# A change to a kernel

A Trainium2 kernel in Tile. Each change is traced through the code before it is run; then its result is given, and at the end why.

## The inputs

From the reference program:

~~~python
kernel_name = 'mk_seq_postln_d2_jaxref_r8_07a1cf'
~~~

The reference program's inputs, by name, type and shape:

~~~text
L0_attn_x: float32 [2, 1024, 128]
L0_attn_mask: bool [256, 256]
L0_attn_Wq: float32 [128, 128]
L0_attn_Wk: float32 [128, 128]
L0_attn_Wv: float32 [128, 128]
L0_attn_Wout: float32 [128, 128]
L0_ffn_wqkv: float32 [2, 128, 1536]
L0_ffn_q_scale: float32 [2, 64]
L0_ffn_k_scale: float32 [2, 64]
L0_ffn_wo: float32 [2, 512, 128]
L0_ffn_ln_g: float32 [2, 128]
L0_ffn_ln_b: float32 [2, 128]
L0_ffn_w1: float32 [2, 128, 682]
L0_ffn_b1: float32 [2, 682]
L0_ffn_w2: float32 [2, 341, 128]
L0_ffn_b2: float32 [2, 128]
L1_attn_Wq: float32 [2, 128, 128]
L1_attn_Wk: float32 [128, 128]
L1_attn_Wv: float32 [128, 128]
L1_attn_Wo: float32 [128, 256]
L1_ffn_gate_w: float32 [128, 8]
L1_ffn_fc_w: float32 [8, 128, 512]
L1_ffn_proj_w: float32 [8, 512, 128]
~~~

## The kernel

This version passes the check below. Parts that the changes do not touch are left out, as marked.

~~~python
from contextlib import ExitStack
import concourse.bass as bass
import concourse.tile as tile
from concourse import mybir
from concourse._compat import with_exitstack
F32 = mybir.dt.float32
AF = mybir.ActivationFunctionType
ALU = mybir.AluOpType
AX = mybir.AxisListType
P = 128
B = 2
T = 1024
D = 128
NBLK = 2
NT = 4
EPS = 1e-5
MASKED = -1.0e30
C_ID, C_SH, C_CARRY, C_BAND, C_BAND0, C_CAUSAL, C_REV, C_ONE, C_SEL = (
    0, 128, 256, 384, 512, 640, 768, 776, 777,
)
C_ALL = 777 + 8 * 128
@with_exitstack
def transformer_kernel(ctx: ExitStack, tc: tile.TileContext, a, out):
    nc = tc.nc
    blocks = [(b, hf) for hf in range(NBLK) for b in range(B)]
    cp = ctx.enter_context(tc.tile_pool(name="const", bufs=1))
    xp = ctx.enter_context(tc.tile_pool(name="x", bufs=3))
    sp = ctx.enter_context(tc.tile_pool(name="small", bufs=3))
    psum = {}
    def big(name):
        return psum["b"].tile([P, 1024], F32, tag="big", name=name)
    def acc_bank(name):
        return psum["1"].tile([P, 512], F32, tag="acc", name=name)
    def one_bank(name):
        return psum["1"].tile([P, 512], F32, tag="one", name=name)
    cst = cp.tile([P, C_ALL], F32, name="cst")
    nc.sync.dma_start(cst[:, :C_BAND], a["cst"][:, :C_BAND])
    x = {}
    for b, hf in blocks:
        x[b, hf] = xp.tile([P, NT, D], F32, tag=f"x{b}{hf}", name=f"x0_{b}{hf}")
    for hf in range(NBLK):
# ... lines 42 to 44 left out
    wa = cp.tile([P, 4, D], F32, name="wa")
    for n, w in enumerate(("Wq", "Wk", "Wv", "Wout")):
        nc.scalar.dma_start(wa[:, n, :], a[w])
    for hf in range(NBLK):
# ... lines 49 to 57 left out
    causal = cst[:, C_CAUSAL : C_CAUSAL + P]
    revidx = cst[:, C_REV : C_REV + 8]
    onerow = cst[:, C_ONE : C_ONE + 1]
    neghalf = cp.tile([P, 1], F32, name="neghalf")
    nc.vector.memset(neghalf, -0.5)
    def transpose_tiles(ps, src, n):
        for i in range(n):
            nc.tensor.transpose(ps[:, i * P : (i + 1) * P], src(i), ident)
    def norm_factors(y, n):
        st = sp.tile([P, n, 6], F32, tag="ln_st", name="ln_st")
        mv = sp.tile([P, n, 2], F32, tag="ln_mv", name="ln_mv")
        rs = sp.tile([P, n], F32, tag="ln_rs", name="ln_rs")
        for i in range(n):
            nc.vector.bn_stats(st[:, i, :], y[:, i, :])
        for i in range(n):
            nc.vector.bn_aggr(mv[:, i, :], st[:, i, :])
        nc.gpsimd.tensor_scalar_add(rs, mv[:, :, 1], EPS)
        nc.gpsimd.tensor_tensor(rs, rs, neghalf.to_broadcast([P, n]), ALU.pow)
        return mv, rs
    def norm_apply(o, y, factors, n):
        mv, rs = factors
        for i in range(n):
            nc.vector.tensor_scalar(
                o[:, i, :], y[:, i, :], mv[:, i, 0:1], rs[:, i : i + 1], ALU.subtract, ALU.mult
            )
    def layernorm(o, y, n):
        norm_apply(o, y, norm_factors(y, n), n)
    AHEAD = 7
    def first_attention(pool, pool2, psm):
        def ring(name):
            return psm.tile([P, 512], F32, tag="ring", bufs=7, name=name)
        def acc_tile(name):
            return psm.tile([P, 512], F32, tag="aa", bufs=1, name=name)
        UNITS, LATE = 16, 16 + AHEAD
        vps, kts = [], []
        for n in range(3):
            kt = pool.tile([P, T], F32, name=f"kTb{n}")
# ... lines 95 to 97 left out
        for n in range(4):
            qm = pool.tile([P, 512], F32, name=f"qm{n}")
            nc.vector.memset(qm, 0.0)
            qms.append(qm)
        for b in range(B):
            vp = pool.tile([P, 8, 16, 32], F32, name=f"vp{b}")
            nc.gpsimd.memset(vp, 1.0)
            vps.append(vp)
        xTs, zs, alls, qs = {}, {}, {}, {}
        def heads(tile):
            return tile.rearrange("(h r) t -> h r t", r=32)
        def prepare_x(b, hf):
            if hf == 0:
                xTs[b] = pool2.tile([P, T], F32, tag="xT", name=f"xT{b}", bufs=1)
                zs[b] = pool2.tile([P, 8, D], F32, tag="z", name=f"z{b}", bufs=1)
                alls[b] = [
                    pool.tile([P, T], F32, tag=f"all{n}", name=f"all{n}{b}") for n in range(2)
                ]
            ps = ring("ps_xT")
            transpose_tiles(ps, lambda i: x[b, hf][:, i, :], 4)
            part = xTs[b][:, hf * 512 : (hf + 1) * 512]
            (nc.vector.tensor_copy if hf else nc.scalar.copy)(part, ps)
        def project(b, hf, n):
            ps = ring("ps_qk")
            part = slice(hf * 512, (hf + 1) * 512)
            nc.tensor.matmul(ps, wa[:, n, :], xTs[b][:, part], start=True, stop=True)
            if n == 0:
                nc.scalar.activation(alls[b][n][:, part], ps, AF.Copy, scale=8.0 ** -0.5)
            else:
                nc.vector.tensor_copy(alls[b][n][:, part], ps)
        def spread(u):
# ... lines 129 to 137 left out
            for hf, q in enumerate((qa, qb)):
                qs[2 * u + hf] = pool2.tile([P, 512], F32, tag="q", name=f"q{u}{hf}", bufs=5)
                nc.gpsimd.tensor_copy(qs[2 * u + hf], q)
        def prepare_values(b, hf):
            ps = ring("ps_v")
            for i in range(4):
                t = hf * 4 + i
                nc.tensor.matmul(
                    ps[:, i * P : (i + 1) * P], xTs[b][:, t * P : (t + 1) * P], wa[:, 2, :],
                    start=True, stop=True,
                )
            nc.vector.tensor_copy(
                vps[b][:, hf * 4 : hf * 4 + 4, :, 0:8].rearrange("p t h d -> p (t h) d"),
                ps.rearrange("p (n d) -> p n d", d=8),
            )
        mxs, nms = {}, {}
        def max_score(m, h, j):
            q, k = qms[m % 4], kts[m // 2 % 3]
            if h == 0 and j == 0:
                mxs[m] = pool2.tile([P, 4, 4, 2], F32, tag="mx", name=f"mx{m}")
            qt, kh, head = h // 4, h // 2 % 2, 2 * (h % 2) + j
            s = ring("s_max")
            nc.tensor.matmul(
                s, q[32 * head : 32 * head + 32, qt * P : (qt + 1) * P],
                k[32 * head : 32 * head + 32, kh * 512 : (kh + 1) * 512],
                start=True, stop=True,
            )
            mx = mxs[m]
            return lambda: nc.vector.reduce_max(mx[:, head, qt, kh : kh + 1], s, axis=AX.X)
        def max_row(m):
            nm = pool2.tile([P, 16], F32, tag="nm", name=f"nm{m}")
            nc.vector.tensor_reduce(
                nm, mxs.pop(m).rearrange("p h t k -> p (h t) k"), AX.X, ALU.max, negate=True
            )
            nms[m] = nm
        def max_shift(m):
            ps = ring("ps_nm")
            nc.tensor.transpose(ps[:16, :P], nms.pop(m), ident)
            row = pool2.tile([16, P], F32, tag="row", name=f"row{m}")
            nc.vector.tensor_copy(row, ps[:16, :P])
            nc.sync.dma_start(
                heads(qs[m])[:, 8:9, :].rearrange("h r (t c) -> h r t c", c=P), row
            )
        prs, accs, avs = {}, {}, {}
        def exp_score(m, h, j):
            q, k = qs[m], kts[m // 2 % 3]
            kt, head = h // 2, 2 * (1 - h % 2) + j
            if h % 2 == 0 and j == 0:
                prs[m, kt] = pool2.tile([P, 4, 512], F32, tag="pr", name="pr", bufs=5)
            s = ring("s_exp")
            nc.tensor.matmul(
                s, k[32 * head : 32 * head + 32, kt * P : (kt + 1) * P],
                q[32 * head : 32 * head + 32, :], start=True, stop=True,
            )
            pr = prs[m, kt]
            return lambda: nc.scalar.activation(pr[:, head, :], s, AF.Exp)
        def values(m, kt):
            b, g = divmod(m // 2, 4)
            if kt == 0:
                accs[m] = acc_tile("av")
            pr = prs.pop((m, kt))
            for h in range(4):
                nc.tensor.matmul(
                    accs[m][32 * h : 32 * h + 32, :], vps[b][:, kt, 4 * g + h, :], pr[:, h, :],
                    start=(kt == 0), stop=(kt == 7),
                )
            if kt == 7:
                avs[m] = pool2.tile([P, 512], F32, tag="av", name="av")
                nc.scalar.copy(avs[m], accs.pop(m))
        def divide(m):
# ... lines 208 to 213 left out
            rd = sp.tile([P, 4, 4], F32, tag="rd", name="rd")
# ... lines 215 to 223 left out
        def finish_z(b, hf):
            if hf == 0:
                zTs[b] = pool2.tile([P, T], F32, tag="xT", name=f"zT{b}", bufs=1)
            ps = ring("ps_zT")
            transpose_tiles(ps, lambda i: zs[b][:, hf * 4 + i, :], 4)
            part = zTs[b][:, hf * 512 : (hf + 1) * 512]
            (nc.vector.tensor_copy if hf else nc.scalar.copy)(part, ps)
        def finish_out(b, hf):
# ... lines 232 to 238 left out
            y = xp.tile([P, NT, D], F32, tag="y", bufs=2, name=f"y{b}{hf}")
# ... lines 240 to 243 left out
            xn = xp.tile([P, NT, D], F32, tag=f"x{b}{hf}", name=f"x1_{b}{hf}")
            layernorm(xn, y, NT)
            x[b, hf] = xn
        also = {}
        def at(step, f, *args):
            also.setdefault(step, []).append((f, args))
        prepares = [(prepare_x, 0), (prepare_x, 1)]
# ... lines 251 to 255 left out
        for hf in range(2):
# ... lines 257 to 268 left out
        for hf in range(2):
            prepare_values(0, hf)
        stream = []
        for t in range(LATE + 16 * UNITS):
            m, h = divmod(t, 16)
            me, he = divmod(t - LATE, 16)
            pair_m = [(t, max_score, m, h, j) for j in range(2)] if m < UNITS else []
            pair_e = [(t, exp_score, me, he, j) for j in range(2)] if 0 <= me < UNITS else []
            stream += pair_m + pair_e if h % 2 == 0 else pair_e + pair_m
        LAG = 2
        due = [(LATE + 16 * m + 2 * kt + 1 + LAG, m, kt) for m in range(UNITS) for kt in range(8)]
        i = 0
        while i < len(stream) or due or also:
            t = stream[i][0] if i < len(stream) else 10 ** 6
            for group in (4, 3):
                part = stream[i : i + group]
                i += len(part)
                for consume in [f(*args) for _, f, *args in part]:
                    consume()
            t = stream[i][0] if i < len(stream) else 10 ** 6
            n_done = 0
            while due and due[0][0] <= t and (n_done == 0 or i >= len(stream)):
                _, m, kt = due.pop(0)
                values(m, kt)
                n_done += 1
                if i >= len(stream) and kt == 7:
                    break
            last = due[0][0] if due else 10 ** 6
            for step in sorted(also):
                if step <= min(t, last):
                    for f, args in also.pop(step):
                        f(*args)
    HID = 341
    CH = [(0, 128), (128, 128), (256, 85)]
    def load_local(pool, layer):
# ... lines 304 to 307 left out
        ):
            w[name] = pool.tile(shape, F32, tag=f"{name}{layer}", name=f"{name}_{layer}")
# ... lines 310 to 328 left out
    def local_layers(pool, pool2, psl, ws, tab):
        def double(name):
            return psl.tile([P, 1024], F32, tag="d", bufs=3, name=name)
        def single(name):
            return psl.tile([P, 512], F32, tag="s", bufs=2, name=name)
        x_in = dict(x)
        tabls = []
        for layer in range(2):
            tabl = tab if layer else pool.tile([P, 8, 2, 2, 64], F32, name="tabl0")
# ... lines 338 to 344 left out
        for n in range(5):
            v = pool.tile([P, 8, 65], F32, name=f"vb{n}")
            nc.gpsimd.memset(v[:, :, 64:65], 1.0)
            vbufs.append(v)
        for n in range(5):
            vhbufs.append(pool.tile([P, 8, 65], F32, name=f"vh{n}"))
        N = 32
        tiles = [(layer, b, t) for layer in range(2) for t in range(8) for b in range(B)]
        hTs, x1s, lasts, st = {}, {}, {}, [{} for _ in range(N)]
        def head(layer, b, hf):
            xb = x[b, hf]
            hT = pool2.tile([P, 513], F32, tag="hT", name="hT", bufs=4)
            ps = single("ps_hT")
            transpose_tiles(ps, lambda i: xb[:, i, :], NT)
            nc.scalar.copy(hT[0:64, 0:512], ps[0:64, :])
            nc.vector.tensor_copy(hT[64:128, 1:513], ps[64:128, :])
            if hf == 0:
                nc.gpsimd.memset(hT[64:128, 0:1], 0.0)
            else:
                nc.gpsimd.tensor_copy(hT[64:128, 0:1], hTs[layer, b, 0][64:128, 512:513])
            hTs[layer, b, hf] = hT
            x1s[layer, b, hf] = xp.tile([P, NT, D], F32, tag=f"x{b}{hf}", name=f"xl_{b}{hf}")
        ffs = {}
        def ff_shift(layer, b, hf):
# ... lines 369 to 376 left out
            else:
                lasts[layer, b] = pool2.tile([P, 64], F32, tag="last", name="last", bufs=4)
                nc.gpsimd.tensor_copy(lasts[layer, b], x1[:, 3, 64:128])
            h = pool2.tile([P, NT, D], F32, tag="h", name="h")
# ... lines 381 to 383 left out
        def ff_norm(layer, b, hf):
            f, w = ffs[layer, b, hf], ws[layer]
            norm_apply(f["h"], f["h"], f["ln"], NT)
            ps = single("ps_hn")
            transpose_tiles(ps, lambda i: f["h"][:, i, :], NT)
            hnT = pool2.tile([P, 512], F32, tag="hnT", name="hnT")
            nc.scalar.activation(hnT, ps, AF.Identity, scale=w["lng"], bias=w["lnb"])
            xb2 = pool2.tile([P, NT, D], F32, tag="xb2", name="xb2", bufs=2)
            nc.gpsimd.tensor_add(xb2, x1s[layer, b, hf], w["b2"].unsqueeze(1).to_broadcast([P, NT, D]))
            f["hnT"], f["xb2"], f["mts"] = hnT, xb2, []
        def ff_in(layer, b, hf, c):
# ... lines 395 to 402 left out
            gl = pool2.tile([P, 512], F32, tag="gl", name="gl", bufs=1)
            nc.scalar.activation(gl[:m], ps[:m, 512:], AF.Gelu, bias=w["b1"][:m, 1, c : c + 1])
            mt = pool2.tile([P, 512], F32, tag=f"mt{c}", name=f"mt{c}", bufs=1)
# ... lines 406 to 409 left out
        def ff_out(layer, b, hf):
            f, w = ffs.pop((layer, b, hf)), ws[layer]
            ps = single("ps_w2")
            for i in range(NT):
                for c, (c0, m) in enumerate(CH):
                    nc.tensor.matmul(
                        ps[:, i * P : (i + 1) * P], f["mts"][c][:m, i * P : (i + 1) * P],
                        w["w2"][:m, c, :], start=(c == 0), stop=(c == 2),
                    )
            x2 = xp.tile([P, NT, D], F32, tag=f"x{b}{hf}", name=f"xf_{b}{hf}")
            nc.vector.tensor_add(x2, ps.rearrange("p (t d) -> p t d", d=D), f["xb2"])
            x[b, hf] = x2
        def last_norm(b, hf):
            y = xp.tile([P, NT, D], F32, tag="y", bufs=2, name=f"yl{b}{hf}")
            nc.gpsimd.tensor_add(y, x[b, hf], x_in[b, hf])
            xn = xp.tile([P, NT, D], F32, tag=f"x{b}{hf}", name=f"x2_{b}{hf}")
            layernorm(xn, y, NT)
            x[b, hf] = xn
        def project(n):
            layer, b, t = tiles[n]
            s, w = st[n], ws[layer]
            s["hT"] = hTs[layer, b, t // NT][:, t % NT * P : (t % NT + 1) * P]
            ps = double("ps_qk2")
            for k in (1, 0):
                nc.tensor.matmul(
                    ps[:, k * 512 : (k + 1) * 512], s["hT"], w["wqkv"][:, k * 512 : (k + 1) * 512],
                    start=True, stop=True,
                )
            s["raw"] = pool2.tile([P, 1024], F32, tag="raw", name="raw", bufs=2)
            s["t1"] = pool2.tile([P, 2, 8, 64], F32, tag="t1", name="t1", bufs=3)
            for k in (1, 0):
                nc.scalar.copy(s["raw"][:, k * 512 : (k + 1) * 512], ps[:, k * 512 : (k + 1) * 512])
            for k in (1, 0):
                nc.vector.tensor_mul(
                    s["t1"][:, k], ps[:, k * 512 : (k + 1) * 512].rearrange("p (h d) -> p h d", d=64),
                    tabls[layer][:, t, 0, k, :].unsqueeze(1).to_broadcast([P, 8, 64]),
                )
            s["sq"] = pool2.tile([P, 1024], F32, tag="sq", name="sq", bufs=1)
            nc.scalar.activation(s["sq"], s["raw"], AF.Square)
            s["t2"] = pool2.tile([P, 2, 8, 64], F32, tag="t2", name="t2", bufs=2)
            raw4 = s["raw"].rearrange("p (n h d) -> p n h d", n=2, d=64)
            for lo, hi in ((0, 32), (32, 0)):
                nc.gpsimd.tensor_mul(
                    s["t2"][:, :, :, lo : lo + 32],
                    raw4[:, :, :, hi : hi + 32],
                    tabls[layer][:, t, 1, :, lo : lo + 32].unsqueeze(2).to_broadcast([P, 2, 8, 32]),
                )
        def project_v(n):
            layer, b, t = tiles[n]
            s = st[n]
            ps = single("ps_v2")
            nc.tensor.matmul(ps, s["hT"], ws[layer]["wqkv"][:, 1024:1536], start=True, stop=True)
            s["v"], s["vh"] = vbufs[n % 5], vhbufs[n % 5]
            s["v_ps"] = ps
        def keep_v(n):
            layer, b, t = tiles[n]
            s = st[n]
            nc.scalar.copy(s["v"][:, :, 0:64], s.pop("v_ps").rearrange("p (h d) -> p h d", d=64))
            if t:
                nc.sync.dma_start(s["vh"][0:64], st[n - 2]["v"][64:128])
            else:
                nc.gpsimd.memset(s["vh"][0:64], 0.0)
            nc.sync.dma_start(s["vh"][64:128], s["v"][0:64])
        def rotate(n):
            s = st[n]
            rn = s["rn"] = pool2.tile([P, 16], F32, tag="rn", name="rn", bufs=4)
            nc.vector.reduce_sum(rn, s.pop("sq").rearrange("p (h d) -> p h d", d=64), axis=AX.X)
            nc.gpsimd.tensor_scalar_max(rn, rn, 1e-24)
            nc.gpsimd.tensor_tensor(rn, rn, neghalf.to_broadcast([P, 16]), ALU.pow)
        def rotate_sum(n):
            s = st[n]
            rot = s["rot"] = s["t1"].rearrange("p n h d -> p (n h d)")
            nc.vector.tensor_add(rot, rot, s.pop("t2").rearrange("p n h d -> p (n h d)"))
        def scale_k(n):
            s = st[n]
            k = s["t1"][:, 1]
            nc.gpsimd.tensor_mul(k, k, s["rn"][:, 8:16].unsqueeze(2).to_broadcast([P, 8, 64]))
        def transpose_qk(n):
            layer, b, t = tiles[n]
            s = st[n]
            ps = double("ps_rot")
            transpose_tiles(ps, lambda j: s["rot"][:, j * P : (j + 1) * P], 8)
            s["qT"] = pool2.tile([P, 4, P], F32, tag="qT2", name="qT2", bufs=1)
            kT = s["kT"] = pool2.tile([P, 4, 192], F32, tag="kT2", name="kT2", bufs=4)
            nc.scalar.copy(kT[:, :, 64:192], ps[:, 512:].rearrange("p (c k) -> p c k", c=4))
            nc.scalar.copy(s["qT"].rearrange("p c q -> p (c q)"), ps[:, :512])
            if t:
                nc.gpsimd.tensor_copy(kT[:, :, 0:64], st[n - 2]["kT"][:, :, 128:192])
            else:
                nc.gpsimd.memset(kT[:, :, 0:64], 0.0)
        def scores(n):
            layer, b, t = tiles[n]
            s = st[n]
            ps = double("ps_sim")
            psv = ps.rearrange("p (r c k) -> p r c k", r=2, k=P)
            for c in range(4):
                for win in range(2):
                    for r in range(2):
                        nc.tensor.matmul(
                            psv[64 * win : 64 * win + 64, r, c, :],
                            s["qT"][64 * r : 64 * r + 64, c, 64 * win : 64 * win + 64],
                            s["kT"][64 * r : 64 * r + 64, c, 64 * win : 64 * win + P],
                            start=True, stop=True,
                        )
            pm = s["pm"] = pool2.tile([P, 8, P], F32, tag="pm", name="pm", bufs=2)
            for r in range(2):
                nc.vector.tensor_add(
                    pm[:, 4 * r : 4 * r + 4, :], psv[:, r],
                    (band0 if t == 0 else band).unsqueeze(1).to_broadcast([P, 4, P]),
                )
            nb = s["nb"] = pool2.tile([P, 8], F32, tag="nb", name="nb", bufs=2)
            nc.vector.tensor_reduce(nb, pm, AX.X, ALU.max)
            nb3 = nb.rearrange("p (r c) -> p r c", r=2)
            nc.vector.scalar_tensor_tensor(
                nb3, nb3, -1.0, s["rn"][:, 0:8].rearrange("p (c r) -> p r c", r=2), ALU.mult, ALU.mult
            )
        def exps(n):
            s = st[n]
            for k in range(8):
                head = 2 * (k % 4) + k // 4
                nc.scalar.activation(
                    s["pm"][:, k, :], s["pm"][:, k, :], AF.Exp,
                    scale=s["rn"][:, head : head + 1], bias=s["nb"][:, k : k + 1],
                )
        def transpose_p(n):
            s = st[n]
            ps = double("ps_pT")
            transpose_tiles(ps, lambda k: s["pm"][:, k, :], 8)
            pT = s["pT"] = pool2.tile([P, 8, P], F32, tag="pT", name="pT", bufs=1)
            nc.scalar.copy(pT.rearrange("p n q -> p (n q)"), ps)
        def outputs(n):
            s = st[n]
            ps = s["po"] = double("ps_o")
            for r in range(2):
                for c in range(4):
                    for win in range(2):
                        nc.tensor.matmul(
                            ps[64 * win : 64 * win + 64, r * 512 + c * 65 : r * 512 + (c + 1) * 65],
                            s["pT"][:, 4 * r + c, 64 * win : 64 * win + 64],
                            s["v" if win else "vh"][:, 2 * c + r, :],
                            start=True, stop=True,
                        )
        def divide(n):
            s = st[n]
            po = s.pop("po").rearrange("p (r x) -> p r x", r=2)[:, :, :260].rearrange(
                "p r (c d) -> p r c d", d=65
            )
            rs = sp.tile([P, 2, 4], F32, tag="rs", name="rs", bufs=4)
            nc.vector.reciprocal(rs, po[:, :, :, 64])
            o = s["o"] = pool2.tile([P, 4, 2, 64], F32, tag="o", name="o", bufs=2)
            nc.vector.tensor_mul(
                o.rearrange("p c r d -> p r c d"), po[:, :, :, 0:64],
                rs.unsqueeze(3).to_broadcast([P, 2, 4, 64]),
            )
        def transpose_o(n):
            s = st[n]
            ps = single("ps_oT")
            transpose_tiles(ps, lambda c: s["o"][:, c].rearrange("p r d -> p (r d)"), 4)
            oT = s["oT"] = pool2.tile([P, 4, P], F32, tag="oT", name="oT", bufs=1)
            nc.scalar.copy(oT.rearrange("p c q -> p (c q)"), ps)
        def add_out(n):
            layer, b, t = tiles[n]
            s = st[n]
            ps = single("ps_wo")
            for c in range(4):
                nc.tensor.matmul(
                    ps[:, :D], s["oT"][:, c, :], ws[layer]["wo"][:, c, :], start=(c == 0), stop=(c == 3)
                )
            s["wo_ps"] = ps
        def add_x(n):
            layer, b, t = tiles[n]
            nc.vector.tensor_add(
                x1s[layer, b, t // NT][:, t % NT, :], st[n].pop("wo_ps")[:, :D],
                x[b, t // NT][:, t % NT, :],
            )
        more = {}
        def at(step, f, *args):
            more.setdefault(step, []).append((f, args))
        for layer in range(2):
# ... lines 589 to 600 left out
        for hf in range(NBLK):
            for b in range(B):
                head(0, b, hf)
        def run(f, n):
            if 0 <= n < N:
                f(n)
        for step in range(N + 9):
            run(scale_k, step - 1)
            run(transpose_qk, step - 2)
            run(transpose_p, step - 3)
            run(project, step)
            run(scores, step - 2)
            run(transpose_o, step - 4)
            run(outputs, step - 3)
            run(exps, step - 2)
            run(rotate, step)
            run(project_v, step)
            run(divide, step - 3)
            run(add_out, step - 4)
            run(rotate_sum, step)
            run(add_x, step - 4)
            run(keep_v, step)
            for f, args in more.pop(step, ()):
                f(*args)
        assert not more
    def second_attention(pool, pool2, wc, woc, cs):
        kTs = {b: pool.tile([P, T], F32, name=f"kTc{b}") for b in range(B)}
        vs = {b: pool.tile([P, 8, D], F32, name=f"vc{b}") for b in range(B)}
        for b, hf in blocks:
            xb = x[b, hf]
            ps = one_bank("ps_xTc")
            transpose_tiles(ps, lambda i: xb[:, i, :], NT)
            xT = pool2.tile([P, 512], F32, tag="xTc", name="xTc")
            nc.scalar.copy(xT, ps)
            y = xp.tile([P, NT, D], F32, tag="y", bufs=2, name=f"yc{b}{hf}")
            for i in range(NT):
                t = hf * NT + i
                ps = big("ps_qkv")
                nc.tensor.matmul(
                    ps[:, :512], xT[:, i * P : (i + 1) * P], wc, start=True, stop=True
                )
                nc.scalar.copy(vs[b][:, t, :], ps[:, 384:512])
                q4 = ps[:, :384].rearrange("p (n s d) -> p n s d", n=3, s=2)
                t1 = pool2.tile([P, 3, 2, 64], F32, tag="t1c", name="t1c")
                t2 = pool2.tile([P, 3, 2, 64], F32, tag="t2c", name="t2c")
                nc.vector.tensor_mul(
                    t1.rearrange("p n s d -> p (n s) d"),
                    q4.rearrange("p n s d -> p (n s) d"),
                    cs[:, t, 0, :].unsqueeze(1).to_broadcast([P, 6, 64]),
                )
                nc.vector.tensor_mul(
                    t2.rearrange("p n s d -> p (n s) d"),
                    q4.rearrange("p n s d -> p (n s) d"),
                    cs[:, t, 1, :].unsqueeze(1).to_broadcast([P, 6, 64]),
                )
                rot = pool2.tile([P, 3, 2, 64], F32, tag="rotc", name="rotc")
                nc.gpsimd.tensor_sub(rot[:, :, 0, :], t1[:, :, 0, :], t2[:, :, 1, :])
                nc.gpsimd.tensor_add(rot[:, :, 1, :], t1[:, :, 1, :], t2[:, :, 0, :])
                ps = one_bank("ps_rotc")
                transpose_tiles(ps, lambda n: rot[:, n].rearrange("p s d -> p (s d)"), 3)
                qT = pool2.tile([P, 2, P], F32, tag="qTc", name="qTc")
                nc.scalar.activation(
                    qT.rearrange("p n q -> p (n q)"), ps[:, :256], AF.Copy, scale=float(D) ** -0.5
                )
                nc.vector.tensor_copy(kTs[b][:, t * P : (t + 1) * P], ps[:, 256:384])
                n_k = (t + 1) * P
                pc = pool2.tile([P, 2, T], F32, tag="pc", name="pc")
                sums = sp.tile([P, 2], F32, tag="sumc", name="sumc")
                nmx = sp.tile([P, 2], F32, tag="nmxc", name="nmxc")
                for n in range(2):
                    ps = big("ps_sc")
                    for k0 in range(0, n_k, 512):
                        k1 = min(k0 + 512, n_k)
                        nc.tensor.matmul(
                            ps[:, k0:k1], qT[:, n, :], kTs[b][:, k0:k1], start=True, stop=True
                        )
                    nc.vector.tensor_add(ps[:, n_k - P : n_k], ps[:, n_k - P : n_k], causal)
                    nc.vector.tensor_reduce(
                        nmx[:, n : n + 1], ps[:, :n_k], AX.X, ALU.max, negate=True
                    )
                    nc.scalar.activation(
                        pc[:, n, :n_k], ps[:, :n_k], AF.Exp,
                        bias=nmx[:, n : n + 1], accum_out=sums[:, n : n + 1],
                    )
                nc.vector.reciprocal(sums, sums)
                pT = pool2.tile([P, 8, 2, P], F32, tag="pTc", name="pTc")
                for k0 in range(0, t + 1, 4):
                    k1 = min(k0 + 4, t + 1)
                    ps = big("ps_pTc")
                    transpose_tiles(
                        ps,
                        lambda j: pc[:, j % 2, (k0 + j // 2) * P : (k0 + j // 2 + 1) * P],
                        2 * (k1 - k0),
                    )
                    copy = nc.scalar.copy if k0 else nc.vector.tensor_copy
                    copy(
                        pT[:, k0:k1].rearrange("p k n q -> p (k n q)"), ps[:, : 256 * (k1 - k0)]
                    )
                ot = acc_bank("ps_oc")
                for kt in range(t + 1):
                    nc.tensor.matmul(
                        ot[:, :256], vs[b][:, kt, :], pT[:, kt].rearrange("p n q -> p (n q)"),
                        start=(kt == 0), stop=(kt == t),
                    )
                oT = pool2.tile([P, 2, P], F32, tag="oTc", name="oTc")
                nc.scalar.copy(oT.rearrange("p n q -> p (n q)"), ot[:, :256])
                ps = one_bank("ps_woc")
                for n in range(2):
                    nc.tensor.matmul(
                        ps[:, n * P : (n + 1) * P], oT[:, n, :], woc[:, n, :],
                        start=True, stop=True,
                    )
                nc.vector.scalar_tensor_tensor(
                    y[:, i, :], ps[:, :P], sums[:, 0:1], xb[:, i, :], ALU.mult, ALU.add
                )
                nc.vector.scalar_tensor_tensor(
                    y[:, i, :], ps[:, P:256], sums[:, 1:2], y[:, i, :], ALU.mult, ALU.add
                )
            xn = xp.tile([P, NT, D], F32, tag=f"x{b}{hf}", name=f"x3_{b}{hf}")
            layernorm(xn, y, NT)
            x[b, hf] = xn
    def experts(pool2, gate, fc, proj):
        for b, hf in blocks:
            xb = x[b, hf]
            ps = one_bank("ps_xTm")
            transpose_tiles(ps, lambda i: xb[:, i, :], NT)
            xT = pool2.tile([P, 512], F32, tag="xTm", name="xTm")
            nc.scalar.copy(xT, ps)
            ps = one_bank("ps_gate")
            for i in range(NT):
                nc.tensor.matmul(
                    ps[:, i * 8 : (i + 1) * 8], xT[:, i * P : (i + 1) * P], gate,
                    start=True, stop=True,
                )
            lg = ps[:, : NT * 8].rearrange("p (t e) -> p t e", e=8)
            rev = revidx.unsqueeze(1).to_broadcast([P, NT, 8])
            def wide(v):
                return v.unsqueeze(2).to_broadcast([P, NT, 8])
            def tile8(tag):
                return sp.tile([P, NT, 8], F32, tag=tag, name=tag)
            def tile1(tag):
                return sp.tile([P, NT], F32, tag=tag, name=tag)
# ... lines 743 to 747 left out
            def best(n):
                m = tile1(f"g_m{n}")
                nc.vector.reduce_max(m, ex, axis=AX.X)
                oh = tile8(f"g_oh{n}")
                nc.vector.tensor_tensor(oh, ex, wide(m), ALU.is_equal)
                nc.vector.tensor_mul(oh, oh, rev)
                at = tile1(f"g_at{n}")
                nc.vector.reduce_max(at, oh, axis=AX.X)
                nc.vector.tensor_tensor(oh, oh, wide(at), ALU.is_equal)
                won = tile8(f"g_won{n}")
                nc.vector.tensor_mul(won, oh, ex)
                return m, won
# ... lines 760 to 769 left out
            wT = pool2.tile([8, 512], F32, tag="wT", name="wT")
            nc.scalar.copy(wT, ps[:8, :])
            oT = acc_bank("ps_moe")
            for e in range(8):
# ... lines 774 to 777 left out
                we = pool2.tile([P, 512], F32, tag="we", name="we")
                nc.vector.tensor_copy(we, psw)
                for f2 in range(2):
# ... lines 781 to 787 left out
                    g = pool2.tile([P, 2, 512], F32, tag="gm", name="gm", bufs=3)
# ... lines 789 to 795 left out
            oS = pool2.tile([P, 512], F32, tag="oS", name="oS")
# ... lines 797 to 799 left out
            y = xp.tile([P, NT, D], F32, tag="y", bufs=2, name=f"ym{b}{hf}")
            nc.vector.tensor_add(y, ps.rearrange("p (t d) -> p t d", d=D), xb)
            xn = xp.tile([P, NT, D], F32, tag=f"x{b}{hf}", name=f"x4_{b}{hf}")
            layernorm(xn, y, NT)
            x[b, hf] = xn
    def store():
        for b, hf in blocks:
            nc.sync.dma_start(
                out[b, hf * 512 : (hf + 1) * 512].rearrange("(t p) d -> p t d", p=P), x[b, hf]
            )
    wl = ctx.enter_context(tc.tile_pool(name="wl", bufs=1))
    ws = [load_local(wl, 0)]
    tab = wl.tile([P, 8, 2, 2, 64], F32, name="tab")
    nc.sync.dma_start(tab, a["tab"].rearrange("(t p) a b d -> p t a b d", p=P))
    wc = wl.tile([P, 512], F32, name="wc")
    nc.sync.dma_start(wc, a["wc"])
    cs = wl.tile([P, 8, 2, 64], F32, name="cs")
    nc.sync.dma_start(cs, a["cs"].rearrange("(t p) s d -> p t s d", p=P))
    woc = wl.tile([P, 2, D], F32, name="woc")
    nc.sync.dma_start(woc, a["woc"].rearrange("(n p) d -> p n d", p=P))
    gate = wl.tile([P, 8], F32, name="gate")
    nc.sync.dma_start(gate, a["gate_w"])
    ws.append(load_local(wl, 1))
    ordered = {mybir.EngineType.PE, mybir.EngineType.Activation, mybir.EngineType.DVE}
    with (
        tc.tile_pool(name="a1", bufs=1) as p1, tc.tile_pool(name="a2", bufs=2) as p2,
        tc.tile_pool(name="psm", bufs=1, space=bass.MemoryType.PSUM) as psm,
        tc.manual_schedule(engines=ordered),
    ):
        first_attention(p1, p2, psm)
    with (
        tc.tile_pool(name="l1", bufs=1) as p1, tc.tile_pool(name="l2", bufs=1) as p2,
        tc.tile_pool(name="psl", bufs=1, space=bass.MemoryType.PSUM) as psl,
        tc.manual_schedule(engines=ordered | {mybir.EngineType.Pool}),
    ):
        local_layers(p1, p2, psl, ws, tab)
    psum["b"] = ctx.enter_context(tc.tile_pool(name="psb", bufs=3, space=bass.MemoryType.PSUM))
    psum["1"] = ctx.enter_context(tc.tile_pool(name="ps1", bufs=1, space=bass.MemoryType.PSUM))
    we = ctx.enter_context(tc.tile_pool(name="we", bufs=1))
    fc = we.tile([P, 8, 512], F32, name="fc")
    proj = we.tile([P, 8, 4, D], F32, name="proj")
# ... lines 841 to 843 left out
    with tc.tile_pool(name="c1", bufs=1) as p1, tc.tile_pool(name="c2", bufs=2) as p2:
        second_attention(p1, p2, wc, woc, cs)
    with tc.tile_pool(name="m2", bufs=2) as p2:
        experts(p2, gate, fc, proj)
    store()
def _constants():
    import numpy as np
    f = np.float32
    cst = np.zeros((P, C_ALL), f)
# ... lines 853 to 871 left out
    scale = base[None] ** ((t - f(T // 2)) / f(32))[:, None]
# ... lines 873 to 880 left out
    cs = np.stack([np.cos(ang), np.sin(ang)], axis=1).astype(f)
    return {"cst": cst, "tab": tab, "cs": cs}
_PLAIN = {
# ... lines 884 to 889 left out
def kernel(**inputs):
# ... lines 891 to 904 left out
    for k, v in data.items():
        v = np.ascontiguousarray(v)
        arrays[f"in_{k}"] = v
        aps[k] = nc.dram_tensor(f"in_{k}", v.shape, mybir.dt.from_np(v.dtype), kind="ExternalInput").ap()
    out = nc.dram_tensor("out", (B, T, D), F32, kind="ExternalOutput").ap()
# ... lines 910 to 914 left out
~~~

## The check

Each version is built for the chip and then run in the instruction-level simulator with its race detector on. The run must end, and the outputs must be finite and agree with the reference within bounds. A version can fail by a data race, a semaphore race, a deadlock, NaN or inf, wrong values, a read of memory that it has not written, or a refusal by the build. The simulator fills memory that was never written with NaN and refuses most reads of bytes that still belong to an earlier tile. Tile gives a tile its slot at its first write; tiles of one tag take their slots in the order in which the code first writes them, while other ready work may be reordered; a deadlock over slots is found when the kernel is built.

## Change 1, to the kernel above

~~~diff
--- before.py
+++ after.py
@@ -155,7 +155,7 @@
             q, k = qms[m % 4], kts[m // 2 % 3]
             if h == 0 and j == 0:
                 mxs[m] = pool2.tile([P, 4, 4, 2], F32, tag="mx", name=f"mx{m}")
-            qt, kh, head = h // 4, h // 2 % 2, 2 * (h % 2) + j
+            qt, kh, head = h // 4, h // 2 % 2, h % 2 + 2 * j
             s = ring("s_max")
             nc.tensor.matmul(
                 s, q[32 * head : 32 * head + 32, qt * P : (qt + 1) * P],
@@ -181,7 +181,7 @@
         prs, accs, avs = {}, {}, {}
         def exp_score(m, h, j):
             q, k = qs[m], kts[m // 2 % 3]
-            kt, head = h // 2, 2 * (1 - h % 2) + j
+            kt, head = h // 2, 1 - h % 2 + 2 * j
             if h % 2 == 0 and j == 0:
                 prs[m, kt] = pool2.tile([P, 4, 512], F32, tag="pr", name="pr", bufs=5)
             s = ring("s_exp")
@@ -272,10 +272,11 @@
         for t in range(LATE + 16 * UNITS):
             m, h = divmod(t, 16)
             me, he = divmod(t - LATE, 16)
-            pair_m = [(t, max_score, m, h, j) for j in range(2)] if m < UNITS else []
-            pair_e = [(t, exp_score, me, he, j) for j in range(2)] if 0 <= me < UNITS else []
-            stream += pair_m + pair_e if h % 2 == 0 else pair_e + pair_m
-        LAG = 2
+            for j in range(2):
+                one_m = [(t, max_score, m, h, j)] if m < UNITS else []
+                one_e = [(t, exp_score, me, he, j)] if 0 <= me < UNITS else []
+                stream += one_m + one_e if h % 2 == 0 else one_e + one_m
+        LAG = 3
         due = [(LATE + 16 * m + 2 * kt + 1 + LAG, m, kt) for m in range(UNITS) for kt in range(8)]
         i = 0
         while i < len(stream) or due or also:
@@ -623,102 +624,146 @@
             for f, args in more.pop(step, ()):
                 f(*args)
         assert not more
-    def second_attention(pool, pool2, wc, woc, cs):
+    def second_attention(pool, pool2, psc, wc, woc, cs):
+        def double(name):
+            return psc.tile([P, 1024], F32, tag="d", bufs=3, name=name)
+        def single(name):
+            return psc.tile([P, 512], F32, tag="s", bufs=2, name=name)
+        N = 16
+        tiles = [(b, t) for t in range(8) for b in range(B)]
         kTs = {b: pool.tile([P, T], F32, name=f"kTc{b}") for b in range(B)}
         vs = {b: pool.tile([P, 8, D], F32, name=f"vc{b}") for b in range(B)}
-        for b, hf in blocks:
-            xb = x[b, hf]
-            ps = one_bank("ps_xTc")
-            transpose_tiles(ps, lambda i: xb[:, i, :], NT)
-            xT = pool2.tile([P, 512], F32, tag="xTc", name="xTc")
-            nc.scalar.copy(xT, ps)
-            y = xp.tile([P, NT, D], F32, tag="y", bufs=2, name=f"yc{b}{hf}")
-            for i in range(NT):
-                t = hf * NT + i
-                ps = big("ps_qkv")
-                nc.tensor.matmul(
-                    ps[:, :512], xT[:, i * P : (i + 1) * P], wc, start=True, stop=True
-                )
-                nc.scalar.copy(vs[b][:, t, :], ps[:, 384:512])
-                q4 = ps[:, :384].rearrange("p (n s d) -> p n s d", n=3, s=2)
-                t1 = pool2.tile([P, 3, 2, 64], F32, tag="t1c", name="t1c")
-                t2 = pool2.tile([P, 3, 2, 64], F32, tag="t2c", name="t2c")
+        xTs, ys, st = {}, {}, [{} for _ in range(N)]
+        def head(b, hf):
+            ps = single("ps_xTc")
+            transpose_tiles(ps, lambda i: x[b, hf][:, i, :], NT)
+            xTs[b, hf] = pool2.tile([P, 512], F32, tag="xTc", name="xTc", bufs=4)
+            nc.scalar.copy(xTs[b, hf], ps)
+            ys[b, hf] = pool2.tile([P, NT, D], F32, tag="yc", name=f"yc{b}{hf}", bufs=4)
+        def project(n):
+            b, t = tiles[n]
+            s = st[n]
+            hf, i = divmod(t, NT)
+            ps = s["ps"] = single("ps_qkv")
+            nc.tensor.matmul(
+                ps, xTs[b, hf][:, i * P : (i + 1) * P], wc, start=True, stop=True
+            )
+        def rotate(n):
+            b, t = tiles[n]
+            s = st[n]
+            ps = s.pop("ps")
+            q4 = ps[:, :384].rearrange("p (n d) -> p n d", d=64)
+            t1 = pool2.tile([P, 3, 2, 64], F32, tag="t1c", name="t1c", bufs=2)
+            t2 = pool2.tile([P, 3, 2, 64], F32, tag="t2c", name="t2c", bufs=2)
+            for k, o in enumerate((t1, t2)):
                 nc.vector.tensor_mul(
-                    t1.rearrange("p n s d -> p (n s) d"),
-                    q4.rearrange("p n s d -> p (n s) d"),
-                    cs[:, t, 0, :].unsqueeze(1).to_broadcast([P, 6, 64]),
-                )
-                nc.vector.tensor_mul(
-                    t2.rearrange("p n s d -> p (n s) d"),
-                    q4.rearrange("p n s d -> p (n s) d"),
-                    cs[:, t, 1, :].unsqueeze(1).to_broadcast([P, 6, 64]),
-                )
-                rot = pool2.tile([P, 3, 2, 64], F32, tag="rotc", name="rotc")
-                nc.gpsimd.tensor_sub(rot[:, :, 0, :], t1[:, :, 0, :], t2[:, :, 1, :])
-                nc.gpsimd.tensor_add(rot[:, :, 1, :], t1[:, :, 1, :], t2[:, :, 0, :])
-                ps = one_bank("ps_rotc")
-                transpose_tiles(ps, lambda n: rot[:, n].rearrange("p s d -> p (s d)"), 3)
-                qT = pool2.tile([P, 2, P], F32, tag="qTc", name="qTc")
+                    o.rearrange("p n s d -> p (n s) d"), q4,
+                    cs[:, t, k, :].unsqueeze(1).to_broadcast([P, 6, 64]),
+                )
+            nc.scalar.copy(vs[b][:, t, :], ps[:, 384:512])
+            rot = s["rot"] = pool2.tile([P, 3, 2, 64], F32, tag="rotc", name="rotc", bufs=2)
+            nc.gpsimd.tensor_sub(rot[:, :, 0, :], t1[:, :, 0, :], t2[:, :, 1, :])
+            nc.gpsimd.tensor_add(rot[:, :, 1, :], t1[:, :, 1, :], t2[:, :, 0, :])
+        def transpose_qk(n):
+            b, t = tiles[n]
+            s = st[n]
+            ps = single("ps_rotc")
+            transpose_tiles(ps, lambda k: s["rot"][:, k].rearrange("p s d -> p (s d)"), 3)
+            s["qT"] = pool2.tile([P, 2, P], F32, tag="qTc", name="qTc", bufs=2)
+            nc.scalar.activation(
+                s["qT"].rearrange("p n q -> p (n q)"), ps[:, :256], AF.Copy, scale=float(D) ** -0.5
+            )
+            nc.vector.tensor_copy(kTs[b][:, t * P : (t + 1) * P], ps[:, 256:384])
+        def scores(n):
+            b, t = tiles[n]
+            s = st[n]
+            n_k = (t + 1) * P
+            s["pc"] = pool2.tile([P, 2, T], F32, tag="pc", name="pc", bufs=2)
+            s["sums"] = pool2.tile([P, 2], F32, tag="sumc", name="sumc", bufs=4)
+            nmx = pool2.tile([P, 2], F32, tag="nmxc", name="nmxc", bufs=2)
+            for k in range(2):
+                ps = double("ps_sc")
+                for k0 in range(0, n_k, 512):
+                    k1 = min(k0 + 512, n_k)
+                    nc.tensor.matmul(
+                        ps[:, k0:k1], s["qT"][:, k, :], kTs[b][:, k0:k1], start=True, stop=True
+                    )
+                nc.vector.tensor_add(ps[:, n_k - P : n_k], ps[:, n_k - P : n_k], causal)
+                nc.vector.tensor_reduce(nmx[:, k : k + 1], ps[:, :n_k], AX.X, ALU.max, negate=True)
                 nc.scalar.activation(
-                    qT.rearrange("p n q -> p (n q)"), ps[:, :256], AF.Copy, scale=float(D) ** -0.5
-                )
-                nc.vector.tensor_copy(kTs[b][:, t * P : (t + 1) * P], ps[:, 256:384])
-                n_k = (t + 1) * P
-                pc = pool2.tile([P, 2, T], F32, tag="pc", name="pc")
-                sums = sp.tile([P, 2], F32, tag="sumc", name="sumc")
-                nmx = sp.tile([P, 2], F32, tag="nmxc", name="nmxc")
-                for n in range(2):
-                    ps = big("ps_sc")
-                    for k0 in range(0, n_k, 512):
-                        k1 = min(k0 + 512, n_k)
-                        nc.tensor.matmul(
-                            ps[:, k0:k1], qT[:, n, :], kTs[b][:, k0:k1], start=True, stop=True
-                        )
-                    nc.vector.tensor_add(ps[:, n_k - P : n_k], ps[:, n_k - P : n_k], causal)
-                    nc.vector.tensor_reduce(
-                        nmx[:, n : n + 1], ps[:, :n_k], AX.X, ALU.max, negate=True
-                    )
-                    nc.scalar.activation(
-                        pc[:, n, :n_k], ps[:, :n_k], AF.Exp,
-                        bias=nmx[:, n : n + 1], accum_out=sums[:, n : n + 1],
-                    )
-                nc.vector.reciprocal(sums, sums)
-                pT = pool2.tile([P, 8, 2, P], F32, tag="pTc", name="pTc")
-                for k0 in range(0, t + 1, 4):
-                    k1 = min(k0 + 4, t + 1)
-                    ps = big("ps_pTc")
-                    transpose_tiles(
-                        ps,
-                        lambda j: pc[:, j % 2, (k0 + j // 2) * P : (k0 + j // 2 + 1) * P],
-                        2 * (k1 - k0),
-                    )
-                    copy = nc.scalar.copy if k0 else nc.vector.tensor_copy
-                    copy(
-                        pT[:, k0:k1].rearrange("p k n q -> p (k n q)"), ps[:, : 256 * (k1 - k0)]
-                    )
-                ot = acc_bank("ps_oc")
-                for kt in range(t + 1):
-                    nc.tensor.matmul(
-                        ot[:, :256], vs[b][:, kt, :], pT[:, kt].rearrange("p n q -> p (n q)"),
-                        start=(kt == 0), stop=(kt == t),
-                    )
-                oT = pool2.tile([P, 2, P], F32, tag="oTc", name="oTc")
-                nc.scalar.copy(oT.rearrange("p n q -> p (n q)"), ot[:, :256])
-                ps = one_bank("ps_woc")
-                for n in range(2):
-                    nc.tensor.matmul(
-                        ps[:, n * P : (n + 1) * P], oT[:, n, :], woc[:, n, :],
-                        start=True, stop=True,
-                    )
-                nc.vector.scalar_tensor_tensor(
-                    y[:, i, :], ps[:, :P], sums[:, 0:1], xb[:, i, :], ALU.mult, ALU.add
-                )
-                nc.vector.scalar_tensor_tensor(
-                    y[:, i, :], ps[:, P:256], sums[:, 1:2], y[:, i, :], ALU.mult, ALU.add
-                )
+                    s["pc"][:, k, :n_k], ps[:, :n_k], AF.Exp,
+                    bias=nmx[:, k : k + 1], accum_out=s["sums"][:, k : k + 1],
+                )
+        def transpose_p(n):
+            b, t = tiles[n]
+            s = st[n]
+            nc.vector.reciprocal(s["sums"], s["sums"])
+            s["pT"] = pool2.tile([P, 8, 2, P], F32, tag="pTc", name="pTc", bufs=2)
+            for k0 in range(0, t + 1, 4):
+                k1 = min(k0 + 4, t + 1)
+                ps = double("ps_pTc")
+                transpose_tiles(
+                    ps,
+                    lambda j: s["pc"][:, j % 2, (k0 + j // 2) * P : (k0 + j // 2 + 1) * P],
+                    2 * (k1 - k0),
+                )
+                copy = nc.scalar.copy if k0 == 0 else nc.vector.tensor_copy
+                copy(s["pT"][:, k0:k1].rearrange("p k n q -> p (k n q)"), ps[:, : 256 * (k1 - k0)])
+        def outputs(n):
+            b, t = tiles[n]
+            s = st[n]
+            ot = single("ps_oc")
+            for kt in range(t + 1):
+                nc.tensor.matmul(
+                    ot[:, :256], vs[b][:, kt, :], s["pT"][:, kt].rearrange("p n q -> p (n q)"),
+                    start=(kt == 0), stop=(kt == t),
+                )
+            s["oT"] = pool2.tile([P, 2, P], F32, tag="oTc", name="oTc", bufs=2)
+            nc.scalar.copy(s["oT"].rearrange("p n q -> p (n q)"), ot[:, :256])
+        def add_out(n):
+            b, t = tiles[n]
+            s = st[n]
+            hf, i = divmod(t, NT)
+            ps = single("ps_woc")
+            for k in range(2):
+                nc.tensor.matmul(
+                    ps[:, k * P : (k + 1) * P], s["oT"][:, k, :], woc[:, k, :], start=True, stop=True
+                )
+            y = ys[b, hf][:, i, :]
+            nc.vector.scalar_tensor_tensor(
+                y, ps[:, :P], s["sums"][:, 0:1], x[b, hf][:, i, :], ALU.mult, ALU.add
+            )
+            nc.vector.scalar_tensor_tensor(
+                y, ps[:, P:256], s["sums"][:, 1:2], y, ALU.mult, ALU.add
+            )
+        lns = {}
+        def norm(b, hf):
+            lns[b, hf] = norm_factors(ys[b, hf], NT)
+        def norm_end(b, hf):
             xn = xp.tile([P, NT, D], F32, tag=f"x{b}{hf}", name=f"x3_{b}{hf}")
-            layernorm(xn, y, NT)
+            norm_apply(xn, ys[b, hf], lns[b, hf], NT)
             x[b, hf] = xn
+        def run(f, n):
+            if 0 <= n < N:
+                f(n)
+        for hf in range(NBLK):
+            for b in range(B):
+                head(b, hf)
+        for step in range(N + 3):
+            run(transpose_qk, step - 1)
+            run(transpose_p, step - 2)
+            run(project, step)
+            run(scores, step - 1)
+            run(outputs, step - 2)
+            run(rotate, step)
+            run(add_out, step - 3)
+            for hf in range(NBLK):
+                for b in range(B):
+                    last = 8 * hf + 6 + b
+                    if step == last + 3:
+                        norm(b, hf)
+                    if step == last + 4 or (step == last + 3 and step == N + 2):
+                        norm_end(b, hf)
     def experts(pool2, gate, fc, proj):
         for b, hf in blocks:
             xb = x[b, hf]
@@ -833,16 +878,20 @@
         tc.manual_schedule(engines=ordered | {mybir.EngineType.Pool}),
     ):
         local_layers(p1, p2, psl, ws, tab)
-    psum["b"] = ctx.enter_context(tc.tile_pool(name="psb", bufs=3, space=bass.MemoryType.PSUM))
-    psum["1"] = ctx.enter_context(tc.tile_pool(name="ps1", bufs=1, space=bass.MemoryType.PSUM))
     we = ctx.enter_context(tc.tile_pool(name="we", bufs=1))
     fc = we.tile([P, 8, 512], F32, name="fc")
     proj = we.tile([P, 8, 4, D], F32, name="proj")
     for e in range(8):
         nc.sync.dma_start(fc[:, e, :], a["fc_w"][e])
         nc.sync.dma_start(proj[:, e], a["proj_w"][e].rearrange("(c p) d -> p c d", p=P))
-    with tc.tile_pool(name="c1", bufs=1) as p1, tc.tile_pool(name="c2", bufs=2) as p2:
-        second_attention(p1, p2, wc, woc, cs)
+    with (
+        tc.tile_pool(name="c1", bufs=1) as p1, tc.tile_pool(name="c2", bufs=1) as p2,
+        tc.tile_pool(name="psc", bufs=1, space=bass.MemoryType.PSUM) as psc,
+        tc.manual_schedule(engines=ordered | {mybir.EngineType.Pool}),
+    ):
+        second_attention(p1, p2, psc, wc, woc, cs)
+    psum["b"] = ctx.enter_context(tc.tile_pool(name="psb", bufs=3, space=bass.MemoryType.PSUM))
+    psum["1"] = ctx.enter_context(tc.tile_pool(name="ps1", bufs=1, space=bass.MemoryType.PSUM))
     with tc.tile_pool(name="m2", bufs=2) as p2:
         experts(p2, gate, fc, proj)
     store()
~~~

### Trace

1. Hunks in order.
 - `max_score`: head index `2 * (h % 2) + j` becomes `h % 2 + 2 * j`. It touches row slices of q and k, and columns of `mx`.
 - `exp_score`: head becomes `1 - h % 2 + 2 * j`. It touches `pr[:, head, :]`.
 - Stream: items of a step alternate max/exp. `LAG` goes from 2 to 3, which moves `values` and the life of `pr` (5 slots) and `aa` (1 slot).
 - `second_attention`: becomes a software pipeline over 16 tiles, with PSUM tags "d" (3 × 2 banks) and "s" (2 × 1 bank), `yc` and `xTc` with 4 slots, and `sumc` with 4.
 - Pools: `psb`/`ps1` open after `psc` closes; `c2` has bufs=1; manual order covers PE, ACT, DVE and Pool.

2. Head coverage. For `max_score`, h=0 gives heads 0, 2 and h=1 gives 1, 3, both with qt=0, kh=0. h=6,7 give qt=1, kh=1 and all four heads. h=14,15 give qt=3, kh=1. All 32 cells of `mx` are written. For `exp_score`, h=0 gives 1, 3 and h=1 gives 0, 2 for kt=0; h=15 gives 0, 2 for kt=7. Each `pr` gets four heads before `values`. The allocations at `h == 0 and j == 0` and `h % 2 == 0 and j == 0` still meet the first item of their kind.

3. Does the interleaving alter a boundary with the `also` work? Each step contributes the same number of items, so the sequence of `stream[i][0]` is unchanged. The first exp item of unit m is at step 16m+23, where h=7 is odd, so exp is first before and after. The last exp item is at h=6, even, and last both times. The first max (h=0) stays first and the last max (h=15) stays last. Unit edges keep their stream positions.

4. Ring slots. Groups hold 4 then 3 items, and their consumers follow at once in program order. Seven ring slots hold both groups. Some adjacent matmuls use different row strips; the Trainium skill's PSUM page warns about different row tiles writing one bank. Each item has its own 512-column fp32 ring tile, exactly one bank: `s = ring("s_max")`, `s = ring("s_exp")`. That warning does not apply.

5. Can `LAG = 3` starve `pr`? Relative to unit start, `pr` kt is first written at step 2kt and fully written at 2kt+1. Its `values` is due at 2kt+4, and `pr` kt+5 begins at 2kt+10. An iteration advances 7 items, or 1.75 steps in the steady state, and issues one `values`, while one becomes due every 2 steps. No backlog builds. `values` kt is issued by about 2kt+6, ahead of the reuse. For kt=7, then kt=0 of the next unit, dues are 18 and 20, so the single `aa` bank is copied by `nc.scalar.copy(avs[m], accs.pop(m))` before the next allocation.

6. Does `divide(m)` still follow `values(m, 7)`? That due moves from relative step 17 to 18. `LAG` is assigned after the left-out scheduling lines (257 to 268), so any offset there is set otherwise. If the offset is 18 or more, `due[0][0] <= t` pops the value earlier in the same iteration, and `min(t, last)` guards it. An offset of exactly 17 would run divide too early. The deciding line is left out, so this remains a residual risk only.

7. Pipeline indices in `second_attention`. n=2t+b. Step 0 runs project(0), rotate(0). Step 1 runs transpose_qk(0), project(1), scores(0), rotate(1). Step 2 adds transpose_p(0), outputs(0). Step 3 adds add_out(0). Step 18 runs add_out(15). Thus rot(n) is written at step n and read at n+1, `vs` is written at n and read at n+2, and `kTs` columns up to (t+1)·128 are written by transpose_qk before scores of the same tile. Every earlier t for this b has a smaller n.

8. "s" slots, middle step 8, in code order: rotc(7), qkv(8), oc(6), woc(5). oc takes rotc's slot; rotc's ACT and DVE readers are already traced. woc takes oc's, whose reader is the oT copy in outputs(6), traced before `run(add_out, step - 3)`. qkv's DVE readers in rotate(8) stand behind scores(7), whose PE work precedes woc on PE. The next rotc and the next qkv take the slots of qkv and woc, read in rotate(8) and by the two vector operations. Does any ordered engine wait on its own later work? None does, at the first trips (fewer tiles) or at step 18 (woc only).

9. "d" slots: transpose_p takes one or two tiles, each copied out immediately. scores takes two, each finished by the Exp before the next begins in code. For step 16, transpose_p(14) uses two and scores(15) two over three slots; the fourth waits only for the first pT copy, placed earlier on ACT. No cycle arises.

10. SBUF slots. `pc`: read by transpose_p(n) at n+2, before scores(n+1); two slots suffice. `sumc`: written at n+1, last read at n+3, reused at n+5. `oTc`: outputs(n+1) precedes add_out(n), needing both of two slots; the third is written a step later. `xTc` and `yc` have exactly four live tiles. `pT` is written for all k up to t, and `pc` is read only below n_k. `st` entries keep references, but nothing reads them late.

11. Normalisation timing. For hf=0, last=6,7: add_out at 9,10, norm at 9,10, norm_end at 10,11. For hf=1, last=14,15: norm at 17,18; norm_end at 18 for both, b=1 through `step == N + 2`. `norm(b, hf)` stands above `norm_end`, so `lns` exists. All four rows of y are written by then. `x[b, hf]` is replaced only after its last add_out, so the residual reads the old value. At most two factor sets are live in the three `sp` slots.

12. Engine legality. Pool operands in rotate are `t1`, `t2`, `rot`, all SBUF; pow and add use statistics in SBUF. PSUM reads are on DVE and ACT. The ACT copy of qkv columns 384:512 and the DVE multiplies share a bank; Tile serialises same-bank pairs, so no collision. `q4` as 6×64 matches the flattened 3×2×64 outputs. ps_qkv is 512 fp32, one bank. Each accumulation in `ot` is the only open group in its bank.

13. Space. PSUM: 3·2+2=8 banks for `psc`, then 6+2 for `psb`/`ps1` after it closes; `big`, `one_bank` and `acc_bank` are now used only in experts. SBUF: `c1` 16 KiB, `c2` about 8+8+9+2+16+16+2=61 KiB, and `we` 32 KiB, together about 109 KiB. The local phase's printed tiles come to about 116 KiB over the same persistent pools and fit, so this fits.

14. Forecast weighing. No printed line gives a certain fault. The riskiest new accesses are woc's reuse of the oc bank, closed by `run(outputs, step - 2)` with its oT copy standing before `run(add_out, step - 3)`, and the residual `x` read, closed by norm_end following add_out. The remaining doubt is the unseen offset for divide against `LAG = 3`. A pass is expected.

Verdict before the run: it passes the check (chance of passing: 85 in 100).

### Result

The version deadlocked.

~~~text
DeadlockException: Deadlock detected!
Tile pr_4375 (needed by I-4382, InstActivation from kernel.py::193) is waiting for a slot of tag 'pr' (without tag= or offset=, a tile's tag is its name) of pool 'a2' (bufs=5); all of that tag's slots are held by pr_4297, pr_4313, pr_4326, pr_4342, pr_4362.
Tile s_exp_4404 (needed by I-4405, InstMatmult from kernel.py::188) is waiting for a slot of tag 'ring' of pool 'psm' (bufs=7); all of that tag's slots are held by s_exp_4376, s_exp_4378, s_exp_4380, s_exp_4391, s_exp_4394, s_exp_4396, s_exp_4398.
If the tiles on a line above must be live at the same time, raise bufs= for their tag or give some of them another tag.
  line 959, in kernel: with tile.TileContext(nc) as tc:
~~~

## Trying a fix

All seven `ring` holders are `s_exp`, so this is the tail, where steps hold two items and seven items span 3.5 steps. While the stream lasts, `n_done == 0` permits one `values` per iteration, though one falls due every two steps. Step 5 checked only the steady state. `LAG = 3` moves the due of (14, 2) from 254 to 255, missing the iteration ending at 254; every later `values` slips one iteration. `pr_4375` is then unit 15, kt 5, item 1012. It needs `values(15, 0)`, now at the end of the next iteration, beyond `s_exp_4404`, the eighth score after the block. PE waits for ACT and ACT for PE. A repair must issue that `values` one iteration earlier. Restoring the due does so without 8 KiB for a sixth `pr`, or a changed cap.

~~~diff
--- before.py
+++ after.py
@@ -277,5 +277,5 @@
                 one_e = [(t, exp_score, me, he, j)] if 0 <= me < UNITS else []
                 stream += one_m + one_e if h % 2 == 0 else one_e + one_m
-        LAG = 3
+        LAG = 2
         due = [(LATE + 16 * m + 2 * kt + 1 + LAG, m, kt) for m in range(UNITS) for kt in range(8)]
         i = 0
~~~

With `LAG = 2`, tail iterations issue (14, 3) through (15, 1) singly; (15, 0) comes in the iteration of item 1012, whose seven scores fit the ring. Kt 7 starts at item 1020, leaving only four scores before the final drain. Interleaving leaves tail items unchanged, and every unit's exponentials still precede its `values`. The new heads and the pipelined second attention stay. A second fault there could have been hidden, but its slot orders show no cycle. Chance of passing: 88 in 100.

The patched version passed the check.

The pass confirms that the old lag clears the cycle and that the new heads, interleaving and second attention pass together; the patched version was not run on a chip. It gives up the later lag. "every later `values` slips" is false: (15, 2) to (15, 7) drain in the same last iteration. "must issue" is too: a sixth `pr` slot would break this cycle, if SBUF had room for its 8 KiB. "every unit's exponentials still precede its `values`" holds only kt by kt: `values(m, 0)` comes before the later exponentials of its unit. The ring count of the try leaves out the `also` calls, whose steps stand on left-out lines; for those only the pass speaks. The cap `n_done == 0` stays, so `values` calls still fall behind in the tail.

## Why change 1 failed

On engines held to program order, the call that frees a slot must be queued before its engine runs out of work that it can start. This follows from `manual_schedule`, the printed slot counts and the loop. Before the change `LAG = 2` supplied this by one step: `values(15, 0)`, due at 266, fell in the iteration that ends at 274, directly behind that iteration's own seven scores, which fit the ring.

On a chip. The build stops while the instructions are being ordered, so no program exists and nothing reaches a chip.

The trace in hindsight. Step 5 went wrong. It asked whether `LAG = 3` could starve `pr`, then used "1.75 steps in the steady state" and concluded "No backlog builds". It assumed that this rate holds for the whole stream.

The printed `if m < UNITS` and `if 0 <= me < UNITS` end the max items at step 255 and the exp items at step 278, so the last 23 steps have half the items. A hand run of the last iterations against `n_done == 0`, `bufs=5` and `bufs=7` would have reached item 1019. The claim that `values` kt is issued by about 2kt+6 is false there: `values(15, 0)`, due at 267, comes only once `t` is 278. What the step says of the `aa` bank fails there too: `values(14, 7)` closes the iteration of item 1012, so its copy stands on ACT behind the Exp that waits for `values(15, 0)`, and that call needs the bank.

Step 6 says that the due pops earlier in the same iteration; under a backlog it need not, and there `last` in `min(t, last)` has to hold back the `also` work. Step 4 counted seven ring slots for one iteration and never asked what PE queues behind a stalled Exp.

To carry over. When a change delays the consumer in a manually ordered software pipeline whose consumer calls are capped per trip, run the drain phase by hand, where one stream has ended and each trip covers more steps, and count the slots of every tag that the stalled engines hold.
